# A change to a kernel

A Trainium2 kernel in raw Bass. Each change is traced through the code before it is run; then its result is given, and at the end why.

## The inputs

From the reference program:

~~~python
kernel_name = 'mk_gnn_resnorm_d4_gnn_r8_3c7a00'
~~~

The reference program's inputs, by name, type and shape:

~~~text
x: float32 [6250, 128]
src: int32 [100000]
dst: int32 [100000]
edge_attr_8: float32 [100000, 8]
edge_weight: float32 [100000]
L0_gnn_W1: float32 [128, 128]
L0_gnn_b1: float32 [128]
L0_gnn_W2: float32 [128, 128]
L0_gnn_b2: float32 [128]
L0_gnn_W3: float32 [128, 128]
L0_gnn_b3: float32 [128]
L0_gnn_Wl: float32 [128, 128]
L0_gnn_bl: float32 [128]
L1_gnn_W1_self: float32 [128, 128]
L1_gnn_W1_neigh: float32 [128, 128]
L1_gnn_b1: float32 [128]
L1_gnn_W2_self: float32 [128, 128]
L1_gnn_W2_neigh: float32 [128, 128]
L1_gnn_b2: float32 [128]
L2_gnn_enc_w1: float32 [128, 128]
L2_gnn_enc_b1: float32 [128]
L2_gnn_enc_w2: float32 [128, 128]
L2_gnn_enc_b2: float32 [128]
L2_gnn_conv_w: float32 [5, 128, 128]
L2_gnn_gru_wih: float32 [384, 128]
L2_gnn_gru_whh: float32 [384, 128]
L2_gnn_gru_bih: float32 [384]
L2_gnn_gru_bhh: float32 [384]
L2_gnn_dec_w1: float32 [128, 128]
L2_gnn_dec_b1: float32 [128]
L2_gnn_dec_w2: float32 [128, 128]
L2_gnn_dec_b2: float32 [128]
L3_gnn_W: float32 [128, 128]
L3_gnn_b: float32 [128]
~~~

## The kernel

This version passes the check below. Parts that the changes do not touch are left out, as marked.

~~~python
from collections import namedtuple
from contextlib import ExitStack, contextmanager
import concourse.bass as bass
from concourse import mybir
F32, BF16, F16 = mybir.dt.float32, mybir.dt.bfloat16, mybir.dt.float16
I32, U16 = mybir.dt.int32, mybir.dt.uint16
ALU, ACT, AX = mybir.AluOpType, mybir.ActivationFunctionType, mybir.AxisListType.X
ds = bass.ds
P = 128
D = 128
N = 6250
E = 100000
CHUNKS = -(-N // P)
NP = CHUNKS * P
TAIL = N - (CHUNKS - 1) * P
STEPS = 5
EPS = 1e-5
ARENA = 49088
TB = 16
B = P * TB
NB = -(-E // B)
TILES = NB * TB
EDGES = TILES * P
# ... lines 24 to 26 left out
DUMP = NP * NP
SPARE = 2 * P * TB
ZONES = 36
# ... lines 30 to 35 stand in the diff
UC = 4
UNITS = -(-CHUNKS // UC)
PAD = UNITS * UC
# ... lines 39 to 44 stand in the diff
USED0 = LAP
LN_SCALE = 1024.0
LN_BOUND = 11.5
WEIGHTS = ("W1", "W2", "W3T", "Wl", "W1s", "W1n", "W2s", "W2n", "E1T", "E2T", "D1T", "D2T", "L3W",
# ... lines 49 to 51 left out
def block_width(b):
    return min(BANK, NP - b * BANK)
# ... lines 54 to 74 left out
    def wait(self, back=0):
# ... lines 76 to 78 left out
        base = self.n
# ... lines 80 to 86 left out
    at = [0]
    def take(parts, shape, dtype):
        size = 1
        for s in shape:
            size *= s
        words = -(-size * (2 if dtype in (BF16, F16, U16) else 4) // 32) * 8
        ap = arena[0:parts, at[0]:at[0] + words]
        at[0] += words
        assert at[0] <= arena.shape[1], at[0]
        if dtype != F32:
            ap = ap.bitcast(dtype)
        ap = ap[:, 0:size]
        if len(shape) > 1:
            names = "abcd"[:len(shape)]
            ap = ap.rearrange(f"p ({' '.join(names)}) -> p {' '.join(names)}",
                              **{n: s for n, s in zip(names, shape)})
        return ap
    return take, at
def build_adjacency(nc, io, sems, persist, take, at, psum, c_added):
    W_adj, C_adj, keys = (io[k] for k in ("W_adj", "C_adj", "keys"))
    idx, cnt, deg, ident, zero, wsum = (persist[k] for k in ("idx", "cnt", "deg", "ident", "zero", "wsum"))
    zones, ready, flight, pool_tick = (persist[k] for k in ("zones", "ready", "flight", "pool_tick"))
# ... lines 109 to 114 stand in the diff
    end = at[0]
    at[0] -= EQ_SLOT // 2
    ends = take(P, [2, TILES], I32)
    rest = take(P, [TILES], F32)
    cell, tmp = (take(P, [TILES], I32) for _ in range(2))
    row_ends = take(P, [2, TILES], I32)
    row_key, row_tmp = take(P, [TILES], I32), take(P, [TILES], I32)
    dst_f = take(P, [TILES], F32)
    far, near_ = take(P, [NB], F32), take(P, [NB], F32)
    farthest, nearest, order = take(NB, [1], F32), take(NB, [1], F32), take(NB, [1], F32)
    reach, meets, meets2, landed_by = (take(1, [2, NB], F32) if i == 0 else take(1, [NB - 1], F32) for i in range(4))
    limits, needed = take(NB, [SPLIT], F32), take(NB, [SPLIT], F32)
    last_of = take(SPLIT, [1], F32)
    at[0] = end
    key, flip = (take(P, [TILES], I32) for _ in range(2))
    spare0 = take(P, [2 * TB], I32)
# ... lines 131 to 139 stand in the diff
    w = take(P, [TILES], F32)
    total, more = take(P, [3, TB], F32), take(P, [TB], F32)
    apart = take(P, [2, (TB - DVE_ROWS) * P], BF16)
    mask = take(P, [TB], I32)
    names = "rows_in edges_in key_used ramps ident_set zero_set key_set keys_out far_set far_turned zones_set row_used " \
            "equal_set own_set apart_set late_rows batch_counted cell_set dve_step merged hot_set dump_zeroed x_pad_set needed_set needed_turned"
    s = {n: sems(n) for n in names.split()}
    row_in = [sems(f"row_in{i}") for i in range(2)]
    w_zeroed = [sems(f"w_zeroed{i}") for i in range(2)]
    c_zeroed = [sems(f"c_zeroed{i}") for i in range(2)]
# ... lines 150 to 152 left out
    def block_of(j, i):
        at = row_start(j) + (i - j) * P
# ... lines 155 to 157 left out
    def sync(sp):
        sp.wait_ge(s["zero_set"], 1)
        sp.wait_ge(s["keys_out"], 16)
        W_rows = W_adj[0:DUMP, :].rearrange("(c p k) o -> p c (k o)", p=P, k=NP)
        halves = ((0, HALF_UP), (HALF_UP, CHUNKS))
        C_rows = C_adj[0:DUMP, :].rearrange("(c p k) o -> p c (k o)", p=P, k=NP)
        z16 = zero.bitcast(F16)
        sp.dma_start(W_adj[DUMP:DUMP + SPARE, :].rearrange("(p c) o -> p (c o)", c=2 * TB),
# ... lines 166 to 174 stand in the diff
                    sp.dma_start(table[:, c0:c1, at_:at_ + width],
                                 of[:, 0:width].unsqueeze(1).to_broadcast([P, c1 - c0, width])) \
                        .then_inc(zeroed[u], 16)
        for u in range(2):
            sp.wait_ge(w_zeroed[u], 16 * BLOCKS)
            sp.wait_ge(c_zeroed[u], 16 * BLOCKS)
        sp.wait_ge(s["batch_counted"], 1)
        x, x_nm = io["x"], persist["x_nm"]
        sp.dma_start(x_nm[:, 0:CHUNKS - 1, :],
                     x[0:(CHUNKS - 1) * P, :].rearrange("(c p) f -> p c f", p=P)).then_inc(loaded, 16)
# ... lines 185 to 191 left out
        for to, of in ((row_ends[:, 0, :], io["src"]), (row_ends[:, 1, :], io["dst"])):
            act.dma_start(to, of.rearrange("(p t) -> p t", t=TILES)).then_inc(s["rows_in"], 16)
        for to, of in ((ends[:, 1, :], io["dst_t"]), (ends[:, 0, :], io["src_t"]), (w, io["ew_t"])):
# ... lines 195 to 237 left out
        for to, step in ((ramp, 0), (pcol, 1)):
# ... lines 239 to 241 left out
        pool.iota(rest, [[P, TILES]], base=0, channel_multiplier=1,
                  allow_small_or_imprecise_dtypes=True).then_inc(s["ramps"], 1)
        pool.memset(pool_tick, 0.0).then_inc(s["ramps"], 1)
        pool.iota(order, [[0, 1]], base=1, channel_multiplier=1,
                  allow_small_or_imprecise_dtypes=True).then_inc(s["ramps"], 1)
        pool.iota(landed_by, [[PER_BATCH, NB // 2], [0, 2]], base=0, channel_multiplier=0,
                  allow_small_or_imprecise_dtypes=True).then_inc(s["ramps"], 1)
        for k, (first, n, _) in enumerate(SWEEPS[:SPLIT]):
# ... lines 250 to 273 left out
    def vector(dve):
        step = Count(dve, s["dve_step"])
        def link(ins):
            step.mark(ins)
            step.wait()
        dve.memset(zero, 0.0).then_inc(s["zero_set"], 1)
        dve.memset(persist["x_nm"][:, CHUNKS - 1:, :].rearrange("p a b -> p (a b)"), 0.0).then_inc(s["x_pad_set"], 1)
        def cells(to, of_src, of_dst, high, keep_high=None, keep_low=None):
# ... lines 282 to 305 left out
        dve.tensor_reduce(farthest, psZ, AX, ALU.max).then_inc(s["needed_set"], 1)
# ... lines 307 to 321 left out
        link(dve.tensor_tensor(rest, w, V[:, :, 0], ALU.subtract))
        link(dve.tensor_copy(V[:, :, 1], rest))
# ... lines 324 to 348 stand in the diff
                dve.wait_ge(s["batch_counted"], b - 1)
            for j in range(DVE_ROWS):
                at = row_start(j)
                ins = dve.tensor_scalar(Eq[:, slot, at:at + (TB - j) * P], krow[:, slot, j * P:],
                                        keyf[:, b * TB + j:b * TB + j + 1], None, ALU.is_equal, ALU.add,
# ... lines 354 to 376 stand in the diff
            sums = psS[:, slot, 0:TB * 5].rearrange("p (i c) -> p i c", c=5)
            at = slice(b * TB, (b + 1) * TB)
            dve.tensor_reduce(wsum[:, at], sums[:, :, 0:3], AX, ALU.add)
            dve.tensor_copy(cnt[:, at], sums[:, :, 3])
            dve.scalar_tensor_tensor(out=more, in0=sums[:, :, 4], scalar=-1.0, in1=total[:, b % 3, :], op0=ALU.mult,
                                     op1=ALU.add).then_inc(s["merged"], 1)
            dve.wait_ge(s["merged"], 3 * b + 1)
            dve.tensor_scalar(mask, more, 0.0, -1.0, ALU.is_equal, ALU.mult).then_inc(s["merged"], 1)
            dve.wait_ge(s["merged"], 3 * b + 2)
            dve.tensor_tensor(mask, mask, flip[:, at], ALU.bitwise_and).then_inc(s["merged"], 1)
            dve.wait_ge(s["merged"], 3 * b + 3)
            dve.tensor_tensor(idx[:, at], mask, spare0[:, b % 2 * TB:(b % 2 + 1) * TB], ALU.bitwise_xor).then_inc(s["cell_set"], 1)
        compare(0, 0)
        for b in range(NB):
# ... lines 391 to 396 stand in the diff
    def tensor(pe):
        pe.wait_ge(s["zero_set"], 1)
# ... lines 399 to 402 left out
        pe.transpose(psZ, far, ident).then_inc(s["far_turned"], 1)
# ... lines 404 to 438 left out
def adds_landed(parity):
    return 16 * sum(tiles_of(b) for b in range(parity, NB, 2))
# ... lines 441 to 449 left out
def stage_list():
    stages = [("start", None, (True, None, True)), ("gcn", 0, (True, None, True)), ("gcn", 1, (True, None, True)),
              ("gcn", 2, (False, "ln", False)),
# ... lines 453 to 459 stand in the diff
        self.features = self.inputs = self.gates = self.norms = 0
# ... lines 461 to 474 stand in the diff
    built, w_added, ready_set = (persist[k] for k in ("built", "w_added", "ready_set"))
    flight, flight_set, pool_tick, ticked = (persist[k] for k in ("flight", "flight_set", "pool_tick", "ticked"))
    top = at[0]
    ring32 = take(P, [LAP + 1, SLOT], F32)
    end = at[0]
    at[0] = top
    ring16 = take(P, [LAP + 1, SLOT], F16)
    h_fm = take(P, [PAD * P], F32)
    gate_r, gate_z, pre_n, new_n, diff = (take(P, [BANK], F32) for _ in range(5))
    at[0] = max(end, at[0])
    x_nm = persist["x_nm"]
    top = at[0]
    h_nm = take(P, [PAD, D], F32)
    at[0] = top
    h_parts = take(P, [2, PAD * P], F16)
    sum_fm = take(P, [PAD * P], F32)
    top = at[0]
    chunk32 = take(P, [LAP, D], F32)
    at[0] = top
    own_in = take(P, [2, BANK], F32)
    sum_in = persist["sum_in"]
    unit_out = take(P, [2, UC, D], F32)
    work = take(P, [UC, D], F32)
    weights = persist["weights"]
    wt = {n: weights[:, i, :] for i, n in enumerate(WEIGHTS)}
# ... lines 500 to 505 left out
    W3l, gates = take(P, [D], F32), take(P, [3 * D], F32)
# ... lines 507 to 509 left out
    dinv_w, dinv_c, rdeg, dmask = (take(P, [PAD], F32) for _ in range(4))
    stats, meanvar = take(P, [UC, 6], F32), take(P, [UC, 2], F32)
# ... lines 512 to 524 left out
            "dve_stage act_stage abs_set reach_in reach_set probs_in probs_set " \
            "enc_in enc_set enc_out enc_kept parts_in"
# ... lines 527 to 532 stand in the diff
        return ap[:, ds(j * UC, UC), :]
    def bank_nm(b):
        return psum[:, b, :].rearrange("p (c f) -> p c f", f=D)
    def gpsimd(pool):
        for b in range(NB):
            if b:
                pool.wait_ge(c_added[(b - 1) % 2], batch_before(pool, flight, flight_set, b))
            waited(pool, pool_tick, ticked, NB + b)
# ... lines 541 to 544 left out
        for k, (name, arg, feeds) in enumerate(stages):
# ... lines 546 to 557 left out
    def sync(sp):
# ... lines 559 to 561 left out
        for k, (_, _, feeds) in enumerate(stages):
# ... lines 563 to 571 left out
            for sweep, (first, n, _) in enumerate(SWEEPS):
                c0 = first * BANK
                width = min(n * BANK, NP - c0)
# ... lines 575 to 579 left out
                if added:
# ... lines 581 to 584 left out
                    for u in range(2):
                        sp.wait_ge(added[u], least[u])
                load(0, LAP)
                with sp.Fori(0, LAPS) as i:
                    for u in range(LAP):
# ... lines 590 to 603 stand in the diff
        pe.wait_ge(loaded, 80)
        pe.wait_ge(s["b3_spread"], 1)
        pe.matmul(psum[:, 4, 0:D], wt["W3T"], wt["Wl"], start=True, stop=True).then_inc(s["products"], 1)
        pe.matmul(psum[:, 6, 0:D], wt["W3T"], wt["Wl"], start=True, stop=True).then_inc(s["seconds"], 1)
        pe.matmul(psum[:, 5, 0:D], b3wide, wt["Wl"], start=True, stop=True).then_inc(s["chunk_used"], USED0)
        for k, (name, arg, feeds) in enumerate(stages):
# ... lines 610 to 612 left out
            base_units, base_new = units_before(stages, k), new_before(stages, k)
            def wait_read(j, behind):
                if isinstance(j, int) and j < behind:
                    return
                if name == "decode":
                    pe.wait_ge(s["new_set"], j + (base_new + 1 - behind))
# ... lines 619 to 625 stand in the diff
                    if name == "sage" and not (isinstance(j, int) and j < 2):
                        pe.wait_ge(s["seconds_read"], j + (base.seconds - 1))
                    pe.wait_ge(s["inputs_set"], j + (base.inputs + 1))
                    for c in range(UC):
                        sl = slice(c * D, (c + 1) * D)
                        if name in ("sage", "enc"):
                            own, near = (("W1s", "W1n"), ("W2s", "W2n"))[arg]
# ... lines 633 to 639 stand in the diff
                    wait_read(j, 2)
                    pe.matmul(psum[:, 4 + q, :], wt["D1T"], unit(h_fm, j), start=True, stop=True) \
                        .then_inc(s["products"], 1)
# ... lines 643 to 683 left out
            def chunk(c, slot, sweep, arrivals, begin=False, unit_of=None):
                first, n, bank = SWEEPS[sweep]
                pe.wait_ge(landed[slot], arrivals)
                if wide:
                    pe.wait_ge(s["chunk_set"], c + (base.used - USED0 + 1))
                elif unit_of is not None:
                    pe.wait_ge(s["features_set"], unit_of)
                ring = ring32 if wide else ring16
                slot32 = LAP - 1 if slot == LAP else slot
                for part in range(1 if wide else 2):
                    for b in range(n):
                        width = block_width(first + b)
                        lhs = chunk32[:, slot32, :] if wide else h_parts[:, part, ds(c * P, P)]
# ... lines 697 to 702 stand in the diff
                    to = psum[:, bank + c // UC - first, c % UC * P:c % UC * P + P]
                    for part in range(1 if wide else 2):
# ... lines 705 to 768 left out
            for sweep in range(len(SWEEPS)):
                if sweep:
                    if sweep == 1:
                        pe.wait_ge(s["features_set"], feat + UNITS)
                        if (name, arg) in (("gcn", 2), ("sage", 0)):
                            pe.wait_ge(s["seconds_read"], base.seconds + UNITS)
                    else:
                        pe.wait_ge(s["sum_dve"], base.sum_dve_before) if base.sum_dve_before else None
# ... lines 777 to 783 stand in the diff
                    pe.wait_ge(s["features_set"], feat + UNITS)
                    pe.matmul(psum[:, 7, 0:3 * D], wt[f"cT{NEXT_GRU[name, arg]}"], wih, start=True,
# ... lines 786 to 801 left out
                n = SWEEPS[sweep][1]
                base.sum_dve += n if wide else n // 2
# ... lines 804 to 812 stand in the diff
        act.activation(tick[:, 5:6], cols[:, 0:1], ACT.Copy).then_inc(s["seconds_read"], 1)
        act.activation(tick[:, 6:7], cols[:, 0:1], ACT.Copy).then_inc(s["new_set"], 1)
        act.activation(b3wide, col["b3"].to_broadcast([P, D]), ACT.Copy).then_inc(s["b3_spread"], 1)
        act.wait_ge(s["deg_set"], 2)
        act.activation(dinv_w, dinv_w, ACT.Sqrt).then_inc(s["deg_root"], 1)
        act.activation(dinv_c, dinv_c, ACT.Sqrt).then_inc(s["deg_root"], 1)
        for k, (name, arg, feeds) in enumerate(stages):
            if k:
# ... lines 821 to 832 stand in the diff
                        act.activation(own_in[:, q], unit(h_fm, j), ACT.Copy)
                    act.activation(sum_in[:, q], unit(sum_fm, j), ACT.Copy).then_inc(s["inputs_set"], 1)
# ... lines 835 to 839 left out
            def main(j, q):
# ... lines 841 to 846 left out
                elif name == "gru":
                    act.wait_ge(s["products_read"], j + (base.read + 1))
                    act.activation(new_n, pre_n, ACT.Tanh, bias=col["bi2"]).then_inc(s["new_set"], 1)
                    act.wait_ge(s["unit_set"], j + (base_units + 1))
                    act.activation(unit(h_fm, j), unit_out[:, q].rearrange("p c f -> p (c f)"), ACT.Copy) \
# ... lines 852 to 859 stand in the diff
                    act.wait_ge(s["unit_set"], j + (base_units + 1))
                    act.activation(nodes(x_nm, j), unit_out[:, q], ACT.Copy).then_inc(s["kept"], 1)
# ... lines 862 to 871 left out
                elif name == "decode":
                    act.wait_ge(s["seconds_read"], j + (base.seconds + 1))
                    act.activation(work, work, ACT.Sigmoid).then_inc(s["hi_set"], 1)
                    root(j)
                if wide and name in ("start", "gcn"):
                    act.wait_ge(s["features_set"], j + (base.features + 1))
                    last = isinstance(j, int)
                    for c in ((0,) if last else range(UC)):
                        slot = (LAP - 1, 0, 1, 2)[c] if q == 0 else (3, 4, 5, 6)[c]
                        act.wait_ge(s["chunk_used"], j * UC + (base.used + c - LAP + 1))
# ... lines 882 to 887 stand in the diff
                    lead(j + 2, q)
                if j + 1 < UNITS:
                    main(j + 1, 1 - q)
                act.wait_ge(s["enc_in"], j + 1)
                act.activation(unit(sum_fm, j), psum[:, 4 + q, :], ACT.Relu, bias=col["eb1"]).then_inc(s["enc_set"], 1)
# ... lines 893 to 906 left out
            if feeds:
# ... lines 908 to 913 left out
                for sweep, (first, n, bank) in enumerate(SWEEPS):
                    if wide and sweep:
                        act.wait_ge(s["chunk_used"], base.used)
                        act.activation(chunk32[:, LAP - 1, :], h_nm[:, 0, :], ACT.Copy).then_inc(s["chunk_set"], 1)
                        with act.Fori(0, LAPS) as i:
                            for u in range(LAP):
                                act.wait_ge(s["chunk_used"], i * LAP + (base.used + u - LAP + 2))
                                act.activation(chunk32[:, u, :],
                                               h_nm[:, ds(i * LAP + (u + 1), 1), :].rearrange("p a f -> p (a f)"),
# ... lines 923 to 928 stand in the diff
                            act.wait_ge(s["selfs_added"], base.selfs)
                        scale = 1 / LN_SCALE if feeds[1] == "ln" else down[:, feeds[1]:feeds[1] + 1]
                        for b in range(0, n, 2):
# ... lines 932 to 937 stand in the diff
        step = Count(dve, s["dve_step"])
        base = Bases()
        def link(ins):
            step.mark(ins)
            step.wait()
# ... lines 943 to 970 left out
        dve.tensor_copy(W3l, psum[:, 4, 0:D]).then_inc(s["products_read"], 1)
        link(dve.tensor_tensor(row3l, psum[:, 5, 0:D], row["bl"], ALU.add))
        for k, (name, arg, feeds) in enumerate(stages):
# ... lines 974 to 976 left out
            wide = feeds is not None and feeds[0]
            base_units, base_new = units_before(stages, k), new_before(stages, k)
# ... lines 979 to 999 stand in the diff
                link(dve.tensor_scalar(hi, of, scale, None, ALU.mult))
                dve.scalar_tensor_tensor(out=lo, in0=of, scalar=scale, in1=hi, op0=ALU.mult,
                                         op1=ALU.subtract).then_inc(s["features_set"], 1)
                dve.wait_ge(s["features_set"], j + (base.features + 1))
            def out_free(j, seconds_of=True, kept_of=True):
                if isinstance(j, int) and j < 2:
                    return
                if seconds_of:
                    dve.wait_ge(s["seconds"], j + (base.seconds - 1))
                if kept_of:
                    dve.wait_ge(s["kept"], j + (kept - 1))
            def main(j, q):
                at_ = lambda c: ds(j * UC + c, 1)
# ... lines 1013 to 1016 left out
                elif name == "gcn" and arg < 2:
                    dve.wait_ge(s["products"], j + (base.products + 1))
                    ps = bank_nm(4 + q)
# ... lines 1020 to 1023 left out
                    ins.then_inc(s["products_read"], 1)
                    dve.wait_ge(s["products_read"], j + (base.read + 1))
                    dve.scalar_tensor_tensor(out=nodes(h_nm, j), in0=work, scalar=0.0,
# ... lines 1027 to 1050 stand in the diff
                    for c in range(UC):
                        ins = dve.scalar_tensor_tensor(
                            out=work[:, c, :], in0=near[:, c, :], scalar=rdeg[:, at_(c)],
# ... lines 1054 to 1056 left out
                    dve.tensor_tensor(work, work, own, ALU.add).then_inc(s["products_read"], 1)
                    dve.wait_ge(s["products_read"], j + (base.read + 1))
                    if arg == 0:
                        out_free(j, kept_of=False)
                        dve.tensor_scalar(unit_out[:, q], work, 0.0, None, ALU.max).then_inc(s["unit_set"], 1)
# ... lines 1062 to 1073 left out
                    dve.tensor_tensor(pre_n, pre_n, psum[:, 7, :], ALU.add).then_inc(s["products_read"], 1)
# ... lines 1075 to 1080 left out
                        dve.tensor_tensor(to, diff, new_n, ALU.add).then_inc(s["unit_set"], 1)
                    else:
                        link(dve.tensor_tensor(diff, diff, new_n, ALU.add))
                        dve.tensor_scalar(to, diff, 0.0, None, ALU.max).then_inc(s["unit_set"], 1)
# ... lines 1085 to 1131 left out
            if feeds:
                for sweep, (first, n, bank) in enumerate(SWEEPS):
# ... lines 1134 to 1151 left out
                        link(dve.tensor_scalar(down.bitcast(I32), expo2, 23, None, ALU.logical_shift_left))
                        dve.tensor_copy(tick[:, 4:5], tick[:, 1:2]).then_inc(s["consts_set"], 1)
# ... lines 1154 to 1159 stand in the diff
                    if feeds[2]:
                        dve.wait_ge(s["selfs_added"], base.selfs)
                    scale = 1 / LN_SCALE if feeds[1] == "ln" else \
                        None if feeds[1] is None else down[:, feeds[1]:feeds[1] + 1]
                    for b in range(0, n) if wide else range(1, n, 2):
                        c0, width = (first + b) * BANK, block_width(first + b)
                        if wide:
                            ins = dve.tensor_copy(sum_fm[:, c0:c0 + width], psum[:, bank + b, 0:width])
                        else:
# ... lines 1169 to 1174 stand in the diff
NEXT_GRU = {("enc", 1): 0} | {("gru", n): n + 1 for n in range(STEPS - 1)}
def units_before(stages, k):
    return UNITS * sum((n, a) == ("gcn", 2) or n in ("sage", "enc", "gru", "decode") for n, a, _ in stages[:k])
def new_before(stages, k):
    return 1 + UNITS * sum(n in ("gru", "decode") for n, _, _ in stages[:k])
def hi_before(stages, k):
    return UNITS * sum(n in ("enc", "decode") or (n == "gru" and f is not None) for n, _, f in stages[:k])
# ... lines 1182 to 1188 stand in the diff
        arena = ctx.enter_context(nc.sbuf_tensor("arena", [P, ARENA], F32))
        psum = ctx.enter_context(nc.psum_tensor("psum", [P, 8, BANK], F32))
        def sems(name):
            return ctx.enter_context(nc.semaphore(name))
        take, at = carve(arena)
        persist = dict(idx=take(P, [TILES], I32), cnt=take(P, [TILES], F16), deg=take(P, [2, CHUNKS], F32),
# ... lines 1195 to 1198 left out
        at[0] = start
        persist["zero"] = take(P, [BANK], F32)
        at[0] = start + PAD * D
# ... lines 1202 to 1206 left out
                        ready_set=sems("ready_set"), flight_set=sems("flight_set"))
        top = at[0]
        build = build_adjacency(nc, io, sems, persist, take, at, psum, c_added)
        at[0] = top
        layers = run_layers(nc, io, sems, persist, take, at, psum, c_added)
        block = nc.Block()
        with block:
# ... lines 1214 to 1222 left out
            def _(pool):
# ... lines 1224 to 1226 left out
            def _(dve):
# ... lines 1228 to 1230 left out
            def _(pe):
                build.tensor(pe)
                layers.tensor(pe)
def kernel(**inputs):
    import numpy as np
    import concourse.bacc as bacc
    from concourse.bass_utils import run_bass_kernel_spmd
# ... lines 1238 to 1244 stand in the diff
    named = {"W1": a["L0_gnn_W1"], "W2": a["L0_gnn_W2"], "W3T": a["L0_gnn_W3"].T, "Wl": a["L0_gnn_Wl"],
             "W1s": a["L1_gnn_W1_self"], "W1n": a["L1_gnn_W1_neigh"], "W2s": a["L1_gnn_W2_self"],
# ... lines 1247 to 1264 left out
    io = {n: nc.dram_tensor(f"in_{n}", v.shape, mybir.dt.from_np(v.dtype), kind="ExternalInput").ap()
          for n, v in arrays.items()}
    io["out"] = nc.dram_tensor("out", (N, D), F32, kind="ExternalOutput").ap()
    io["W_adj"] = nc.dram_tensor("W_adj", (DUMP + SPARE, 1), F32, kind="Internal").ap()
    io["C_adj"] = nc.dram_tensor("C_adj", (DUMP + SPARE, 1), F16, kind="Internal").ap()
    io["keys"] = nc.dram_tensor("keys", (EDGES,), I32, kind="Internal").ap()
# ... lines 1271 to 1273 left out
~~~

## The check

Each version is built for the chip and then run in the instruction-level simulator with its race detector on. The run must end, and the outputs must be finite and agree with the reference within bounds. A version can fail by a data race, a semaphore race, a deadlock, NaN or inf, wrong values, a read of memory that it has not written, or a refusal by the build. The simulator fills memory that was never written with NaN and refuses most reads of bytes that still belong to an earlier tile.

## Change 1, to the kernel above

~~~diff
--- before.py
+++ after.py
@@ -30,6 +30,8 @@
 PER_BATCH = 16 * TB
 LAST_TILES = -(-(E - (NB - 1) * B) // P)
 HALF_UP = (CHUNKS + 1) // 2
+ORDER = [0] + [4 * g + u for g in range((NB - 5) // 4) for u in (2, 4, 1, 3)]
+ORDER += [b for u in (0, 1) for b in range(len(ORDER) + u, NB - 1, 2)] + [NB - 1]
 KEY_BIT = 0x50000000
 DVE_ROWS = TB // 2
 BANK = 512
@@ -39,6 +41,7 @@
 BLOCKS = UNITS
 SWEEPS = ((0, 4, 0), (4, 3, 4), (7, 3, 0), (10, 3, 4))
 SPLIT = len(SWEEPS) - 1
+LAST_BANKS = (7, 3)
 SLOT = 4 * BANK
 LAP = 8
 LAPS = (CHUNKS - 1) // LAP
@@ -109,6 +112,8 @@
     built, w_added, flight_set, ticked = (persist[k] for k in ("built", "w_added", "flight_set", "ticked"))
     psS = psum[:, 0:2, :]
     psD = psum[:, 3, :]
+    psRamp, psUpto = psum[:, 2, 0:P], psum[:, 2, P:2 * P]
+    psW = psum[:, 4:6, :].rearrange("p a b -> p (a b)")[:, 0:TILES]
     psZ, psN, psR = psum[0:NB, 4, 0:P], psum[0:NB, 5, 0:P], psum[0:SPLIT, 6, 0:NB]
     psF, psL = psum[0:1, 7, 0:NB], psum[0:1, 7, P:P + NB]
     Eq = take(P, [2, EQ_SLOT], BF16)
@@ -131,9 +136,8 @@
     dlo, dhi = take(P, [TILES], BF16), take(P, [TILES], BF16)
     V = take(P, [TILES, 4], BF16)
     ones, one = take(P, [16], BF16), take(P, [8], F32)
-    ramp, rampb = take(P, [P], F32), take(P, [P], BF16)
+    ramp = take(P, [P], F32)
     pcol = take(P, [1], F32)
-    upto = take(P, [P], BF16)
     krow = take(P, [2, B], F32)
     Et = take(P, [2, TB, P], BF16)
     ohl, ohv = take(P, [TB, P], F32), take(P, [2, TB, 2, CHUNKS], F32)
@@ -166,9 +170,9 @@
                      zero[:, 0:2 * TB]).then_inc(s["dump_zeroed"], 16)
         sp.dma_start(C_adj[DUMP:DUMP + SPARE, :].rearrange("(p c) o -> p (c o)", c=2 * TB),
                      z16[:, 0:2 * TB]).then_inc(s["dump_zeroed"], 16)
-        for z in range(BLOCKS):
-            at_, width = z * BANK, block_width(z)
-            for table, of, zeroed in ((W_rows, zero, w_zeroed), (C_rows, z16, c_zeroed)):
+        for table, of, zeroed in ((W_rows, zero, w_zeroed), (C_rows, z16, c_zeroed)):
+            for z in range(BLOCKS):
+                at_, width = z * BANK, block_width(z)
                 for u, (c0, c1) in enumerate(halves):
                     if z:
                         sp.wait_ge(zeroed[u], 16 * z)
@@ -324,25 +328,27 @@
         link(dve.tensor_tensor(rest, rest, V[:, :, 1], ALU.subtract))
         dve.tensor_copy(V[:, :, 2], rest)
         dve.memset(ones, 1.0)
-        dve.tensor_copy(rampb, ramp)
-        link(dve.tensor_scalar(upto, ramp, pcol[:, 0:1], None, ALU.is_ge))
+        dve.tensor_copy(psRamp, ramp)
+        dve.tensor_copy(psW, w)
+        link(dve.tensor_scalar(psUpto, ramp, pcol[:, 0:1], None, ALU.is_ge))
         keyf = key.bitcast(F32)
-        dve.wait_ge(s["needed_turned"], 3)
-        link(dve.tensor_copy(reach[:, 0, :], psF))
-        link(dve.tensor_copy(reach[:, 1, :], psL))
-        link(dve.tensor_tensor(meets, reach[:, 1, 1:], reach[:, 0, :NB - 1], ALU.is_le))
-        link(dve.tensor_tensor(meets2, reach[:, 1, :NB - 1], reach[:, 0, 1:], ALU.is_le))
-        link(dve.tensor_tensor(meets, meets, meets2, ALU.mult))
-        link(dve.tensor_scalar(meets, meets, float(PER_BATCH), None, ALU.mult))
-        link(dve.tensor_tensor(meets, meets, landed_by, ALU.add))
-        dve.tensor_copy(flight, meets).then_inc(flight_set, 1)
-        link(dve.tensor_reduce(last_of, psR, AX, ALU.max))
-        link(dve.tensor_scalar(last_of, last_of, 2.0, None, ALU.max))
-        link(dve.tensor_copy(ready[:, 1:2], last_of))
-        link(dve.tensor_scalar(ready[:, 0:1], ready[:, 1:2], 1.0, None, ALU.add))
-        link(dve.tensor_scalar(ready, ready, 1, None, ALU.logical_shift_right))
-        dve.tensor_scalar(ready, ready, float(PER_BATCH), float(adds_landed((NB - 1) % 2)), ALU.mult, ALU.min) \
-            .then_inc(persist["ready_set"], 1)
+        def conflicts():
+            dve.wait_ge(s["needed_turned"], 3)
+            link(dve.tensor_copy(reach[:, 0, :], psF))
+            link(dve.tensor_copy(reach[:, 1, :], psL))
+            link(dve.tensor_tensor(meets, reach[:, 1, 1:], reach[:, 0, :NB - 1], ALU.is_le))
+            link(dve.tensor_tensor(meets2, reach[:, 1, :NB - 1], reach[:, 0, 1:], ALU.is_le))
+            link(dve.tensor_tensor(meets, meets, meets2, ALU.mult))
+            link(dve.tensor_scalar(meets, meets, float(PER_BATCH), None, ALU.mult))
+            link(dve.tensor_tensor(meets, meets, landed_by, ALU.add))
+            dve.tensor_copy(flight, meets).then_inc(flight_set, 1)
+            link(dve.tensor_reduce(last_of, psR, AX, ALU.max))
+            link(dve.tensor_scalar(last_of, last_of, 2.0, None, ALU.max))
+            link(dve.tensor_copy(ready[:, 1:2], last_of))
+            link(dve.tensor_scalar(ready[:, 0:1], ready[:, 1:2], 1.0, None, ALU.add))
+            link(dve.tensor_scalar(ready, ready, 1, None, ALU.logical_shift_right))
+            dve.tensor_scalar(ready, ready, float(PER_BATCH), float(adds_landed((NB - 1) % 2)), ALU.mult, ALU.min) \
+                .then_inc(persist["ready_set"], 1)
         def compare(b, slot):
             dve.wait_ge(row_in[slot], 16 * (b // 2 + 1))
             if b >= 2:
@@ -354,23 +360,23 @@
                                         accum_out=total[:, b % 3, j:j + 1])
             ins.then_inc(s["row_used"], 1)
             high, weighted = ohv[:, slot, :, 1, :], ohv[:, slot, :, 0, :]
-            dve.tensor_tensor(high, rampb[:, 0:CHUNKS].unsqueeze(1).to_broadcast([P, TB, CHUNKS]),
+            dve.tensor_tensor(high, psRamp[:, 0:CHUNKS].unsqueeze(1).to_broadcast([P, TB, CHUNKS]),
                               dhi[:, b * TB:(b + 1) * TB].unsqueeze(2).to_broadcast([P, TB, CHUNKS]),
                               ALU.is_equal).then_inc(s["hot_set"], 1)
             if b >= 1:
                 dve.wait_ge(s["batch_counted"], b)
-            dve.tensor_tensor(ohl, rampb.unsqueeze(1).to_broadcast([P, TB, P]),
+            dve.tensor_tensor(ohl, psRamp.unsqueeze(1).to_broadcast([P, TB, P]),
                               dlo[:, b * TB:(b + 1) * TB].unsqueeze(2).to_broadcast([P, TB, P]), ALU.is_equal)
             dve.wait_ge(s["row_used"], b + 1)
             half = TB // 2
             near = Eq[:, slot, 0:half * EQ_PAIR].rearrange("p (r f) -> p r f", f=EQ_PAIR)[:, :, 0:P]
             far = Eq[:, slot, EQ_FAR:EQ_FAR * (half + 1)].rearrange("p (r f) -> p r f", f=EQ_FAR)[:, :, 0:P]
-            dve.tensor_tensor(Et[:, slot, 0:half, :], near, upto.unsqueeze(1).to_broadcast([P, half, P]), ALU.mult)
+            dve.tensor_tensor(Et[:, slot, 0:half, :], near, psUpto.unsqueeze(1).to_broadcast([P, half, P]), ALU.mult)
             dve.wait_ge(s["hot_set"], b + 1)
-            dve.tensor_tensor(weighted, high, w[:, b * TB:(b + 1) * TB].unsqueeze(2).to_broadcast([P, TB, CHUNKS]),
+            dve.tensor_tensor(weighted, high, psW[:, b * TB:(b + 1) * TB].unsqueeze(2).to_broadcast([P, TB, CHUNKS]),
                               ALU.mult)
             dve.wait_ge(s["late_rows"], (b + 1) * (TB - DVE_ROWS))
-            dve.tensor_tensor(Et[:, slot, half:, :], far, upto.unsqueeze(1).to_broadcast([P, half, P]),
+            dve.tensor_tensor(Et[:, slot, half:, :], far, psUpto.unsqueeze(1).to_broadcast([P, half, P]),
                               ALU.mult).then_inc(s["equal_set"], 1)
         def merge(b, slot):
             dve.wait_ge(s["batch_counted"], b + 1)
@@ -391,6 +397,8 @@
             if b + 1 < NB:
                 compare(b + 1, (b + 1) % 2)
             merge(b, b % 2)
+            if b == 0:
+                conflicts()
         link(dve.tensor_copy(deg, psD[:, 0:2 * CHUNKS].rearrange("p (c k) -> p c k", c=2)))
         dve.wait_ge(s["ramps"], 7 + SPLIT)
         dve.tensor_copy(ones, ones).then_inc(built, 1)
@@ -453,7 +461,18 @@
               ("sage", 0, (False, 0, False)),
               ("enc", 1, (False, 1, False))]
     stages += [("gru", n, (False, 1, False)) for n in range(STEPS - 1)]
-    return stages + [("gru", STEPS - 1, None), ("decode", None, (False, "ln", True)), ("last", None, None)]
+    return stages + [("gru", STEPS - 1, None), ("decode", None, (False, "ln", True))]
+def last_layer(stages):
+    last = Bases()
+    for stage in stages:
+        last.advance(*stage)
+    last.units = units_before(stages, len(stages))
+    return last
+def blocks_of(sweep):
+    first, n, _ = SWEEPS[sweep]
+    return range(first, first + n)
+def chunks_of(j):
+    return UC if j < UNITS - 1 else CHUNKS - UC * (UNITS - 1)
 class Bases:
     def __init__(self):
         self.products = self.read = self.seconds = 1
@@ -461,14 +480,14 @@
         self.used, self.sweep, self.selfs, self.sum_dve, self.sum_act = USED0, 0, 0, 0, 0
     def advance(self, name, arg, feeds):
         has = lambda *names: UNITS if name in names else 0
-        self.products += has("gcn", "sage", "enc", "gru", "decode", "last")
+        self.products += has("gcn", "sage", "enc", "gru", "decode")
         self.seconds += has("sage", "enc", "decode") + (UNITS if (name, arg) in
                                                            [("gcn", 2)] + [("gru", n) for n in range(STEPS - 1)] else 0)
         self.features += UNITS if feeds else 0
-        self.inputs += has("gcn", "sage", "enc", "last")
+        self.inputs += has("gcn", "sage", "enc")
         self.gates += has("gru")
-        self.norms += UNITS if (name, arg) in (("gcn", 2), ("enc", 1)) or name in ("decode", "last") else 0
-        self.read += has("gcn", "sage", "enc", "gru", "last")
+        self.norms += UNITS if (name, arg) in (("gcn", 2), ("enc", 1)) or name == "decode" else 0
+        self.read += has("gcn", "sage", "enc", "gru")
 def run_layers(nc, io, sems, persist, take, at, psum, c_added):
     W_adj, C_adj = io["W_adj"], io["C_adj"]
     idx, cnt, deg, ready = (persist[k] for k in ("idx", "cnt", "deg", "ready"))
@@ -527,6 +546,8 @@
     s = {n: sems("l_" + n) for n in names.split()}
     landed = [sems(f"landed{i}") for i in range(LAP + 1)]
     stages = stage_list()
+    last = last_layer(stages)
+    result = h_fm.rearrange("p (c f) -> p c f", f=D)
     def unit(ap, j):
         return ap[:, ds(j * BANK, BANK)]
     def nodes(ap, j):
@@ -590,14 +611,6 @@
                         sp.wait_ge(s["chunk_used"], i * LAP + (used + u - LAP + 2))
                         load(i * LAP + (u + 1), u)
                 used += CHUNKS
-        out = io["out"]
-        norms = units_before(stages, len(stages) - 1)
-        with sp.Fori(0, UNITS - 1) as j:
-            sp.wait_ge(s["unit_set"], j + (norms + 1))
-            sp.dma_start(out[ds(j * BANK, BANK), :].rearrange("(c p) f -> p c f", p=P),
-                         nodes(h_nm, j)).then_inc(s["out_written"], 16)
-        sp.wait_ge(s["unit_set"], norms + UNITS)
-        sp.dma_start(out[(CHUNKS - 1) * P:, :], h_nm[0:TAIL, CHUNKS - 1, :]).then_inc(s["out_written"], 16)
         sp.wait_ge(s["out_written"], 16 * UNITS)
     def tensor(pe):
         base = Bases()
@@ -619,7 +632,7 @@
                 else:
                     pe.wait_ge(s["products_read"], j + (base.read + 1 - behind))
             def products(j, q):
-                if name in ("gcn", "last", "sage", "enc"):
+                if name in ("gcn", "sage", "enc"):
                     wait_read(j, 2)
                     if name == "enc" and j >= 2:
                         pe.wait_ge(s["features_set"], base.features + j - 1)
@@ -633,7 +646,7 @@
                             pe.matmul(psum[:, 6 + q, sl], own_in[:, q, sl], wt[own], start=True, stop=True)
                             rhs = wt[near]
                         else:
-                            rhs = wt["L3W"] if name == "last" else (wt["W1"], wt["W2"], W3l)[arg]
+                            rhs = (wt["W1"], wt["W2"], W3l)[arg]
                         ins = pe.matmul(psum[:, 4 + q, sl], sum_in[:, q, sl], rhs, start=True, stop=True)
                     ins.then_inc(s["products"], 1)
                 elif name == "decode":
@@ -697,6 +710,13 @@
                         ins = pe.matmul(psum[:, bank + b, 0:width], lhs, ring[:, slot, b * BANK:b * BANK + width],
                                         start=begin and part == 0, stop=False, skip_group_check=True)
                 ins.then_inc(s["chunk_used"], 1)
+            def last_product(j):
+                if j >= 2:
+                    pe.wait_ge(s["products_read"], last.read + j - 1)
+                for c in range(chunks_of(j)):
+                    ins = pe.matmul(psum[:, LAST_BANKS[j % 2], c * D:(c + 1) * D],
+                                    sum_fm[:, (j * UC + c) * P:(j * UC + c + 1) * P], wt["L3W"], start=True, stop=True)
+                ins.then_inc(s["products"], 1)
             def own_features(sweep):
                 first, n, bank = SWEEPS[sweep]
                 for c in range(first * UC, min((first + n) * UC, CHUNKS)):
@@ -777,7 +797,16 @@
                         pe.wait_ge(s["sum_act"], base.sum_act_before) if base.sum_act_before else None
                     laps = LAPS * base.sweep
                     chunk(0, LAP, sweep, 16 * (base.sweep + 1), True)
-                    with pe.Fori(0, LAPS) as i:
+                    lap = 0
+                    if name == "decode":
+                        for j in blocks_of(sweep - 1):
+                            for u in range(LAP):
+                                chunk(lap * LAP + (u + 1), u, sweep, 16 * lap + 16 * (laps + 1))
+                            pe.wait_ge(s["sum_dve"], base.sum_dve)
+                            pe.wait_ge(s["sum_act"], base.sum_act)
+                            last_product(j)
+                            lap += 1
+                    with pe.Fori(lap, LAPS) as i:
                         for u in range(LAP):
                             chunk(i * LAP + (u + 1), u, sweep, 16 * i + 16 * (laps + 1))
                 elif (name, arg) in NEXT_GRU:
@@ -804,9 +833,15 @@
                 base.sum_act += 0 if wide else (n + 1) // 2
                 base.used += CHUNKS
                 base.sweep += 1
+            if name == "decode":
+                pe.wait_ge(s["sum_dve"], base.sum_dve)
+                pe.wait_ge(s["sum_act"], base.sum_act)
+                for j in blocks_of(SPLIT):
+                    last_product(j)
             base.advance(name, arg, feeds)
     def scalar(act):
         base = Bases()
+        out = io["out"]
         act.wait_ge(built, 1)
         act.wait_ge(loaded, 80)
         act.activation(first_kept, cols[:, 0:1], ACT.Copy).then_inc(s["kept"], 1)
@@ -821,12 +856,12 @@
                 act.wait_ge(s["dve_stage"], k)
                 act.wait_ge(s["act_stage"], k)
             wide = feeds is not None and feeds[0]
-            norm = (name, arg) in (("gcn", 2), ("enc", 1)) or name in ("decode", "last")
+            norm = (name, arg) in (("gcn", 2), ("enc", 1)) or name == "decode"
             base_units = units_before(stages, k)
             if (name, arg) == ("sage", 0):
                 act.wait_ge(s["consts_set"], 1)
             def lead(j, q):
-                if name in ("gcn", "sage", "enc", "last"):
+                if name in ("gcn", "sage", "enc"):
                     if not isinstance(j, int) or j >= 2:
                         act.wait_ge(s["products"], j + (base.products - 1))
                     if name in ("sage", "enc"):
@@ -852,8 +887,8 @@
                         .then_inc(s["kept"], 1)
                 if norm and name != "decode":
                     root(j)
-            def root(j):
-                act.wait_ge(s["var_set"], j + (base.norms + 1))
+            def root(j, norms=None):
+                act.wait_ge(s["var_set"], j + ((base.norms if norms is None else norms) + 1))
                 act.activation(std, meanvar[:, :, 1], ACT.Sqrt, bias=eps).then_inc(s["std_set"], 1)
             def after(j, q):
                 if (name, arg) == ("gcn", 2):
@@ -882,6 +917,15 @@
                         at_ = ds(j * UC + c, 1)
                         act.activation(chunk32[:, slot, :], h_nm[:, at_, :].rearrange("p a f -> p (a f)"),
                                        ACT.Copy).then_inc(s["chunk_set"], 1)
+            def last_unit(j):
+                root(j, last.norms)
+                act.wait_ge(s["unit_set"], last.units + j + 1)
+                if j < UNITS - 1:
+                    act.dma_start(out[j * BANK:(j + 1) * BANK, :].rearrange("(c p) f -> p c f", p=P),
+                                  nodes(result, j)).then_inc(s["out_written"], 16)
+                else:
+                    act.dma_start(out[(CHUNKS - 1) * P:, :], result[0:TAIL, CHUNKS - 1, :]) \
+                        .then_inc(s["out_written"], 16)
             def encoded(j, q):
                 after(j, q)
                 if j + 2 < UNITS:
@@ -923,6 +967,9 @@
                                                ACT.Copy).then_inc(s["chunk_set"], 1)
                     base.used += CHUNKS
                     base.selfs += feeds[2]
+                    if name == "decode" and sweep:
+                        for j in blocks_of(sweep - 1):
+                            last_unit(j)
                     if not wide:
                         act.wait_ge(s["chunk_used"], base.used)
                         if feeds[2]:
@@ -932,6 +979,9 @@
                             c0, width = (first + b) * BANK, block_width(first + b)
                             act.activation(sum_fm[:, c0:c0 + width], psum[:, bank + b, 0:width], ACT.Copy,
                                            scale=scale).then_inc(s["sum_act"], 1)
+            if name == "decode":
+                for j in blocks_of(SPLIT):
+                    last_unit(j)
             base.advance(name, arg, feeds)
             act.activation(tick[:, 0:1], tick[:, 0:1], ACT.Copy).then_inc(s["act_stage"], 1)
     def vector(dve):
@@ -979,21 +1029,33 @@
             kept = 1 + UNITS * sum(((n, a) in (("gcn", 2), ("enc", 1)) or n in ("decode", "gru"))
                                for n, a, _ in stages[:k])
             dve.wait_ge(s["kept"], kept)
-            def normalise(to):
-                for c in range(UC):
+            def normalise(to, chunks=UC):
+                for c in range(chunks):
                     ins = dve.bn_stats(stats[:, c, :], work[:, c, :])
                 link(ins)
                 dve.tensor_copy(tick[:, 2:3], tick[:, 1:2])
-                for c in range(UC - 1):
-                    dve.bn_aggr(meanvar[:, c, :], stats[:, c, :])
-                dve.bn_aggr(meanvar[:, UC - 1, :], stats[:, UC - 1, :]).then_inc(s["var_set"], 1)
+                for c in range(chunks):
+                    ins = dve.bn_aggr(meanvar[:, c, :], stats[:, c, :])
+                ins.then_inc(s["var_set"], 1)
                 dve.wait_ge(s["std_set"], norm_at[0])
                 link(dve.reciprocal(rstd, std))
-                for c in range(UC):
+                for c in range(chunks):
                     ins = dve.tensor_scalar(to(c), work[:, c, :], meanvar[:, c, 0:1], rstd[:, c:c + 1],
                                             ALU.subtract, ALU.mult)
                 ins.then_inc(s["unit_set"], 1)
             norm_at = [None]
+            def last_unit(j):
+                dve.wait_ge(s["products"], last.products + j + 1)
+                ps = bank_nm(LAST_BANKS[j % 2])
+                for c in range(chunks_of(j)):
+                    ins = dve.scalar_tensor_tensor(out=work[:, c, :], in0=ps[:, c, :],
+                                                   scalar=dinv_c[:, j * UC + c:j * UC + c + 1],
+                                                   in1=x_nm[:, j * UC + c, :], op0=ALU.mult, op1=ALU.add)
+                ins.then_inc(s["products_read"], 1)
+                dve.wait_ge(s["products_read"], last.read + j + 1)
+                norm_at[0] = last.norms + j + 1
+                normalise(lambda c: result[:, j * UC + c, :], chunks_of(j))
+                dve.wait_ge(s["unit_set"], last.units + j + 1)
             def two_parts(of, j, scale=LN_SCALE):
                 hi, lo = (h_parts[:, p_, :].rearrange("p (c f) -> p c f", f=D)[:, ds(j * UC, UC), :]
                           for p_ in range(2))
@@ -1027,24 +1089,19 @@
                                              in1=spread(dinv_w[:, ds(j * UC, UC)]), op0=ALU.max,
                                              op1=ALU.mult).then_inc(s["features_set"], 1)
                     dve.wait_ge(s["features_set"], j + (base.features + 1))
-                elif name in ("gcn", "last"):
-                    dinv = dinv_w if name == "gcn" else dinv_c
+                elif name == "gcn":
                     dve.wait_ge(s["products"], j + (base.products + 1))
                     ps = bank_nm(4 + q)
                     for c in range(UC):
-                        ins = dve.scalar_tensor_tensor(out=work[:, c, :], in0=ps[:, c, :], scalar=dinv[:, at_(c)],
+                        ins = dve.scalar_tensor_tensor(out=work[:, c, :], in0=ps[:, c, :], scalar=dinv_w[:, at_(c)],
                                                        in1=x_nm[:, at_(c), :].rearrange("p a f -> p (a f)"),
                                                        op0=ALU.mult, op1=ALU.add)
                     ins.then_inc(s["products_read"], 1)
                     dve.wait_ge(s["products_read"], j + (base.read + 1))
-                    if name == "last":
-                        normalise(lambda c: h_nm[:, at_(c), :].rearrange("p a f -> p (a f)"))
-                        dve.wait_ge(s["unit_set"], j + (base_units + 1))
-                    else:
-                        out_free(j)
-                        normalise(lambda c: unit_out[:, q, c, :])
-                        dve.wait_ge(s["unit_set"], j + (base_units + 1))
-                        two_parts(unit_out[:, q], j)
+                    out_free(j)
+                    normalise(lambda c: unit_out[:, q, c, :])
+                    dve.wait_ge(s["unit_set"], j + (base_units + 1))
+                    two_parts(unit_out[:, q], j)
                 elif name in ("sage", "enc"):
                     dve.wait_ge(s["products"], j + (base.products + 1))
                     own, near = bank_nm(6 + q), bank_nm(4 + q)
@@ -1154,6 +1211,11 @@
                     if sweep == 0 and (name, arg) in NEXT_GRU:
                         dve.wait_ge(s["probs_set"], NEXT_GRU[name, arg] + 1)
                         dve.tensor_copy(gates, psum[:, 7, 0:3 * D])
+                    if name == "decode" and sweep:
+                        if sweep == 1:
+                            dve.wait_ge(s["kept"], kept + UNITS)
+                        for j in blocks_of(sweep - 1):
+                            last_unit(j)
                     base.used += CHUNKS
                     base.selfs += feeds[2]
                     dve.wait_ge(s["chunk_used"], base.used)
@@ -1169,6 +1231,9 @@
                             ins = dve.tensor_scalar(sum_fm[:, c0:c0 + width], psum[:, bank + b, 0:width], scale,
                                                     None, ALU.mult)
                         ins.then_inc(s["sum_dve"], 1)
+            if name == "decode":
+                for j in blocks_of(SPLIT):
+                    last_unit(j)
             base.advance(name, arg, feeds)
             dve.tensor_copy(tick[:, 1:2], tick[:, 1:2]).then_inc(s["dve_stage"], 1)
     return Programs(sync, scalar, gpsimd, vector, tensor)
@@ -1182,7 +1247,7 @@
 def marks_per_unit(name, arg, feeds):
     if name == "gcn":
         return 3 if arg == 2 else 0
-    return {"start": 0, "sage": 2, "enc": 3, "last": 2,
+    return {"start": 0, "sage": 2, "enc": 3,
             "gru": 3 if feeds else 4, "decode": 5}[name]
 def gnn_kernel(nc, io):
     with ExitStack() as ctx:
@@ -1238,7 +1303,7 @@
     a = {k: np.ascontiguousarray(v) for k, v in inputs.items()}
     def padded(v, fill):
         v = np.concatenate([v, np.full(EDGES - E, fill, v.dtype)]).reshape(NB, B)
-        return v[[b // 4 * 4 + (1, 3, 0, 2)[b % 4] if b < NB - 1 else b for b in range(NB)]].reshape(EDGES)
+        return v[ORDER].reshape(EDGES)
     def by_tile(v):
         return np.ascontiguousarray(v.reshape(TILES, P).T)
     wih, whh = a["L2_gnn_gru_wih"].reshape(3, D, D), a["L2_gnn_gru_whh"].reshape(3, D, D)
~~~

### Trace

1. The hunks, in order.
- `ORDER`: a new host permutation of the 49 batches, used in `padded`.
- `LAST_BANKS = (7, 3)`.
- New PSUM views: `psRamp`, `psUpto` in bank 2; `psW` from bank 4 on.
- `rampb` and `upto` leave SBUF.
- Zeroing loops swapped: all of W, then all of C (`w_zeroed`, `c_zeroed`).
- VectorE writes `psRamp`, `psW`, `psUpto`; the `needed_turned` block becomes `conflicts()`, called after `merge(0, 0)`; `compare` reads the PSUM views.
- Stage "last" removed; `last_layer`, `Bases`, `marks_per_unit` adjusted; `result` aliases `h_fm`.
- The output DMAs move from SP to ScalarE (`out_written`).
- `last_product` (TensorE) and `last_unit` (ScalarE, VectorE) are interleaved with the decode sweeps.

2. Constants: CHUNKS = 49, NP = 6272, NB = 49, TILES = 784, UNITS = 13, LAPS = 6, TAIL = 106.

3. Is `ORDER` a permutation? `(NB - 5) // 4` = 11 groups cover 1..44, and with the leading 0 the length is 45. The comprehension finishes before `+=` extends the list, so `len(ORDER)` stays 45: u = 0 gives 45, 47; u = 1 gives 46; then 48. That is 49 distinct entries.

4. Zeroing: each `zeroed[u]` still gets BLOCKS increments of 16, and `sp.wait_ge(zeroed[u], 16 * z)` is per table. The counts hold in the swapped order.

5. Operands. All three views are fp32, so the VectorE writes are 4-byte. Each `tensor_tensor` in `compare` takes one PSUM input: `psRamp` with `dhi`/`dlo`, `psUpto` with `near`/`far`, `psW` with `high`. The write `dve.tensor_copy(psW, w)` spans bank 4 whole and columns 0..271 of bank 5; reads are 16 columns at `b * TB`, and 512 is a multiple of 16, so none straddles. The `link` on the `psUpto` write precedes `compare(0, 0)`. Bank 2 has no other printed user in the build.

6. Who else uses banks 4 and 5 in the build? `psZ = psum[0:NB, 4, 0:P]` and `psN = psum[0:NB, 5, 0:P]` lie inside `psW`: partitions 0..48, columns 0..127 of each bank. TensorE writes `pe.transpose(psZ, far, ident).then_inc(s["far_turned"], 1)`; VectorE reads `dve.tensor_reduce(farthest, psZ, AX, ALU.max).then_inc(s["needed_set"], 1)`, printed at line 306, ahead of the new write.

7. Is the transpose ordered before the `psW` write? The passing reduce needs `psZ` written, and the wait for it stands in left-out lines before 306. It is on VectorE's queue ahead of the new write, so the TensorE write of `psZ` does not appear exposed. The writer and reader of `psN` are not printed.

8. Is the reduce at 306 complete before `psW` overwrites its source? Between them stand `link(dve.tensor_tensor(rest, w, V[:, :, 0], ALU.subtract))` and two more links; each marks a later VectorE instruction and waits for it. The Trainium skill, "PSUM — Partial Sum Buffer", states that VectorE's queue is strict FIFO and that an engine-attached increment fires on completion. Three waited instructions separate the read from the write, which closes the `psZ` overwrite.

9. What does the moved `dve.wait_ge(s["needed_turned"], 3)` uncover? It guarded `psF`, `psL`, `psR` (banks 7, 7, 6), three increments for three views. `conflicts()` keeps the wait before those reads, and VectorE touches neither bank earlier. In the old code `compare(0, 0)` also followed it; its new reads are banks 2 and 4, which those three writes do not name. The sources `reach`, `meets`, `limits`, `needed`, `last_of`, `farthest` are carved after `at[0] -= EQ_SLOT // 2`.

10. Which bytes is that? `Eq` is `[2, EQ_SLOT]` bf16, about EQ_SLOT words; stepping back EQ_SLOT // 2 words lands on slot 1 of `Eq`. If `block_of`'s triangle gives EQ_SLOT = 136 × 128 = 17408 elements, slot 1 is 8704 words; its definition is left out. The aliased list takes 1568 + 784 + 1568 + 1568 + 1568 + 784 = 7840 words to the end of `dst_f`; `far`, `near_` add 112 (7952); `farthest`, `nearest`, `order` add 24 (7976); `reach` 104, `meets`, `meets2`, `landed_by` 48 each (8224); `limits`, `needed`, `last_of` 24 (8248). All of it fits inside slot 1, and `at[0] = end` confirms it is meant to overlay.

11. When is slot 1 first written? The loop runs, for b = 0, `compare(1, 1)`, then `merge(0, 0)`, then `conflicts()`. So `compare(1, 1)` writes `Eq[:, 1, at:at + (TB - j) * P]` for j = 0..7 before `conflicts()` runs. With consecutive triangular rows these are 16+15+…+9 = 100 blocks, 12800 elements, 6400 words: short of 7840. But `EQ_PAIR` and `EQ_FAR` show a paired layout, and rows 8..15 are written by another engine, signalled by `late_rows`, for which `compare(1, 1)` waits `(b + 1) * (TB - DVE_ROWS)` = 16. All 136 blocks of slot 1 are therefore written before `conflicts()`. The strides agree: the `far` view spans `EQ_FAR * (half + 1)` elements, which with rows paired to 17 blocks fills the slot to near its end.

12. Consequence. `landed_by` was written once by `pool.iota(landed_by, ...)` and is read in `link(dve.tensor_tensor(meets, meets, landed_by, ALU.add))`. By then words 8176..8223 of partition 0 would hold bf16 0/1 pairs of batch 1, so `flight` would be wrong. `reach`, `meets`, `last_of` writes would also land in slot 1, which TensorE reads for batch 1 after `equal_set`; `conflicts()` waits for no `batch_counted` = 2.

13. Test of steps 10 to 12. Lines 113-114 of the old file end with `Eq = take(...)` directly before `end = at[0]`, as the hunk shows, so the overlay on slot 1 is read from printed lines. Its length is not: EQ_SLOT, `row_start` and the late-row writer are left out. TensorE must hold the whole upper triangle per slot, at least 136 blocks less the 16 diagonal blocks kept in `Et`, and `near`/`far` read the diagonals from `Eq` too, so 8704 words is the lower bound unless late rows store fewer. Offset 7976..8248 lies within. The `conflicts()` writes then meet TensorE's batch 1 reads with only `batch_counted` ≥ 1 waited: unordered. TensorE's reads of `needed`, `farthest` for `needed_turned` also lose their order before slot 1 writes.

14. The last layer. Banks 7 and 3 are free in sweeps 1 (4..6), 2 (0..2), 3 (4..6); bank 3 of sweep 0 is evacuated under `sum_dve`/`sum_act` waits. Reuse is closed by `products_read` ≥ `last.read + j - 1`. `result` over `h_fm` waits `kept + UNITS`. Thirteen DMAs meet `16 * UNITS`; j = 12 has one chunk, while `root` reads four initialised columns. Laps 4, 3, 3 stay below 6.

15. Weighing. The later hunks close. The first fault expected is in the build: `conflicts()` now runs after slot 1 of `Eq` is filled, and its scratch overlays that slot while TensorE reads it for batch 1. The race detector should report this before a corrupt `flight` can cause a hang or wrong values. The finding leans on the unprinted size of EQ_SLOT.

Verdict before the run: it fails with a data race (chance of passing: 30 in 100).

### Result

The version failed with a data race.

~~~text
RaceCondition: Single-core race (core 0)
WRITE(arena) without proper synchronization with prior op READ(arena) which is PE instruction #4, but this WRITE is only synchronized with PE instructions through #3.
Prior Instruction I-20632 :  PE Matmult wait:S[needed_set]>=2 out=[dt.float32@psum_set+3584:[[4096, 1], [1, 49]]] in=[dt.float32@arena_set+1280:[[49088, 49], [1, 49]], dt.float32@arena_set+30312:[[49088, 49], [1, 1]]] start_tensor_calc=True stop_tensor_calc=True is_transpose=True tile_size=(64, 32) tile_position=(0, 0)  update:S[needed_turned]++1
Current Instruction I-16533 : DVE TensorScalarPtr out=[dt.bfloat16@arena_set+59952:[[98176, 128], [1, 1152]], dt.float32@arena_set+47815:[[49088, 128], [1, 1]]] in=[dt.float32@arena_set+38624:[[49088, 128], [1, 1152]], dt.float32@arena_set+31599:[[49088, 128], [1, 1]]] op0=AluOpType.is_equal reverse0=False op1=AluOpType.add reverse1=False apply_transpose=False is_tensor_scalar_addr=False is_scalar_tensor_tensor=False is_tensor_tensor_scan=False negate_second_output=False  update:S[row_used]++1
~~~

## Trying a fix

Steps 10 to 13 found it. The DVE write at `arena_set+59952`, 1152 elements, is row 7 of `Eq` slot 1. It covers words 29976 to 30551; the PE transpose into bank 7 reads `farthest` at 30312. `conflicts()` with its `needed_turned` wait must precede `compare(0, 0)`.

~~~diff
--- before.py
+++ after.py
@@ -393,4 +393,5 @@
             dve.wait_ge(s["merged"], 3 * b + 3)
             dve.tensor_tensor(idx[:, at], mask, spare0[:, b % 2 * TB:(b % 2 + 1) * TB], ALU.bitwise_xor).then_inc(s["cell_set"], 1)
+        conflicts()
         compare(0, 0)
         for b in range(NB):
@@ -398,6 +399,4 @@
                 compare(b + 1, (b + 1) % 2)
             merge(b, b % 2)
-            if b == 0:
-                conflicts()
         link(dve.tensor_copy(deg, psD[:, 0:2 * CHUNKS].rearrange("p (c k) -> p c k", c=2)))
         dve.wait_ge(s["ramps"], 7 + SPLIT)
~~~

VectorE again waits for all three turned results and reads its scratch before any comparison, as in the passing kernel, so the unprinted late-row waits keep the order they had. A call between `compare(0, 0)` and the loop would rest on those waits. No count or space changes. The PSUM views stay; the transposes for `needed_turned` write banks 6 and 7, away from them. The remaining risk is the last layer, which the failing run never reached. Chance of passing: 76 in 100.

The patched version passed the check.

The run confirms that the order restored by the patch clears the fault and that the last layer passes; the patched version was not run on a chip. The patch orders more than the reported pair needs. The cause's "must precede `compare(0, 0)`" is stricter than the message: that call's printed rows write slot 0, and `farthest` lies in slot 1, so for this pair the wait must precede `compare(1, 1)`. Whether the late rows of slot 1 would allow a call between the two rests on left-out lines. The deferral of `conflicts()` is given up. Scratch moved out of the overlay is another place to mend.

## Why change 1 failed

The rule is from the Trainium skill, "Trainium Architecture — The Big Picture": engines are ordered only by semaphores, and unsynchronised access to the same memory is a real hazard. Before the change, `dve.wait_ge(s["needed_turned"], 3)` preceded every `compare`.

A chip would be harmed (not run): whatever TensorE's timing, VectorE's row 7 covers the first 16 words of `landed_by` before `conflicts()` reads it into `flight`.

The trace in hindsight. Steps 10 to 13 decided it; step 13's last sentence names the reported pair. Step 15 instead ranked the `conflicts()` writes against TensorE's batch 1 reads first; the run stopped earlier, in `compare(1, 1)`.

Step 10's guess "slot 1 is 8704 words" is off: the message's addresses give 9216 (words 22360 to 31575). Step 11's "6400 words: short of 7840" holds only for consecutive rows, a layout the step itself set aside: row 7 starts at word 7616 of the slot and ends at 8191, so VectorE's own rows cover `farthest` at 7952. Step 11 also misreads the `far` view: its slice ends at `EQ_FAR * (half + 1)` and spans `EQ_FAR * half` elements. Steps 7, 10, 11 and 13 rested on left-out lines. Step 14's finding that the last layer closes agrees with the patched version, which passed with those hunks in place.

To carry over. When a block that holds a semaphore wait is deferred past a loop trip, list the instructions that now run ahead of the wait and check whether they write bytes aliased (by a rewound allocator) with what the awaited engine or the deferred block still reads.
